# A change to a kernel

A Trainium2 kernel in raw Bass. Each change is traced through the code before it is run; then its result is given, and at the end why.

## The inputs

The reference program's inputs, by name, type and shape:

~~~text
x: float32 [32, 128, 256]
ctx_1024: float32 [32, 128, 256]
mask_BxS2_bf1: bool [32, 128]
L0_attn_w_ln1: float32 [256]
L0_attn_w_ln2: float32 [256]
L0_attn_W_qkvz: float32 [256, 3072]
L0_attn_W_ba: float32 [256, 16]
L0_attn_conv_w: float32 [2048, 4]
L0_attn_dt_bias: float32 [8]
L0_attn_A_log: float32 [8]
L0_attn_gate_norm_w: float32 [128]
L0_attn_W_out: float32 [1024, 256]
L0_attn_W_router: float32 [256, 8]
L0_attn_W_gate_e: float32 [8, 256, 128]
L0_attn_W_up_e: float32 [8, 256, 128]
L0_attn_W_down_e: float32 [8, 128, 256]
L0_xattn_Wq: float32 [256, 256]
L0_xattn_bq: float32 [256]
L0_xattn_Wk: float32 [256, 256]
L0_xattn_bk: float32 [256]
L0_xattn_Wv: float32 [256, 256]
L0_xattn_bv: float32 [256]
L0_xattn_Wo: float32 [256, 256]
L0_xattn_bo: float32 [256]
L0_ffn_col_emb: float32 [16, 256]
L0_ffn_gate_w1: float32 [256, 128]
L0_ffn_gate_b1: float32 [128]
L0_ffn_gate_w2: float32 [128, 16]
L0_ffn_gate_b2: float32 [16]
L0_ffn_W_cols: float32 [16, 256, 64]
L0_ffn_b_cols: float32 [16, 64]
L0_ffn_proj_w: float32 [1024, 256]
L0_ffn_proj_b: float32 [256]
L0_ffn_ln_g: float32 [256]
L0_ffn_ln_b: float32 [256]
~~~

## The kernel

This version passes the check below. Parts that the changes do not touch are left out, as marked.

~~~python
from contextlib import ExitStack
import numpy as np
import concourse.bass as bass
import concourse.mybir as mybir
F32 = mybir.dt.float32
BF16 = mybir.dt.bfloat16
U8 = mybir.dt.uint8
U32 = mybir.dt.uint32
ALU = mybir.AluOpType
ACT = mybir.ActivationFunctionType
AX_X = mybir.AxisListType.X
P = 128
D = 256
KC = D // P
HK, HV = 4, 8
DK = 128
QK_BLOCKS = 2 * HK
CONV_BLOCKS = QK_BLOCKS + HV
TAPS = 4
CONV_DIM = CONV_BLOCKS * P
NEXP = 8
NH, HD = 16, 16
NCOL = 16
# ... lines 24 to 28 left out
FILL = 1e8 * HD ** 0.5
# ... lines 30 to 36 left out
CONST_COLS = _at
# ... lines 38 to 57 left out
def spread():
    return ((np.arange(NCOL)[:, None] == np.arange(8 * P)[None, :] // 64) * 1.0).astype(np.float32)
class Signal:
    def __init__(self, ctx, nc, name, per=1):
        self.sem = ctx.enter_context(nc.semaphore(name))
        self.per = per
    def __call__(self, n, c=None):
        c = self.per if c is None else c
        return (self.sem, n * self.per if c == self.per else n * self.per - (self.per - c))
# ... lines 67 to 89 stand in the diff
          wc_d, bc_d, wp_d, bp_d, lng_d, lnb_d, out_d):
    B = x_d.shape[0]
    with ExitStack() as ctx:
        def sb(name, shape, dt=F32):
            return ctx.enter_context(nc.sbuf_tensor(name, shape, dt))
        def sig(name, per=1):
            return Signal(ctx, nc, name, per)
        const = sb("const", [P, CONST_COLS])
        wqkvz = sb("wqkvz", [P, KC, CONV_DIM + HV * P])
        wba = sb("wba", [P, KC, 2 * HV])
        convw = sb("convw", [P, CONV_BLOCKS, TAPS])
        ln12 = sb("ln12", [P, 2, KC])
        lnrow = sb("lnrow", [P, 2 * KC, P])
        dtb = sb("dtb", [P, HV])
        negA = sb("negA", [P, HV])
        gnw = sb("gnw", [P, 1])
        wout = sb("wout", [P, HV, D])
        wr = sb("wr", [P, KC, NEXP])
        wg = sb("wg", [P, KC, NEXP * P])
        wu = sb("wu", [P, KC, NEXP * P])
        wd = sb("wd", [P, NEXP, D])
        wq = sb("wq", [P, KC, 2 * P])
        wk = sb("wk", [P, KC, 2 * P])
        wv = sb("wv", [P, KC, D])
        wo = sb("wo", [P, 2, D])
        bq = sb("bq", [P, 2])
        bk = sb("bk", [P, 2])
        rows = sb("rows", [P, 5, D])
        BV, BO, BP, LG, LB = range(5)
        ce_stat = sb("ce_stat", [NCOL, 4])
        cenT = sb("cenT", [P, KC, NCOL])
        w1 = sb("w1", [P, KC, P])
        b1 = sb("b1", [P, 1])
        w2 = sb("w2", [P, NCOL])
        b2 = sb("b2", [P, NCOL])
        wc = sb("wc", [P, KC, NCOL * 64])
        bc = sb("bc", [P, 8])
        wp = sb("wp", [P, 8, D])
        ident_bf = sb("ident_bf", [P, P], BF16)
        below_bf = sb("below_bf", [P, 4 * P], BF16)
        spread_bf = sb("spread_bf", [P, 8 * P], BF16)
        ones = sb("ones", [P, 32])
        nhalf = sb("nhalf", [P, NCOL])
# ... lines 133 to 136 left out
        xin = sb("xin", [P, D])
        xres = sb("xres", [P, D])
        junk_a = sb("junk_a", [P, D])
# ... lines 140 to 172 left out
        core = u
# ... lines 174 to 183 left out
        junk_b = junk_a
# ... lines 185 to 212 left out
        spread_in = flat[0:NCOL, 0:8, :].rearrange("p a f -> p (a f)")
# ... lines 214 to 221 left out
        lg = sb("lg", [P, 8, NCOL])
        LBIAS, LTANH, LSIG, LOGIT, LTE, LNUM, LDEN, LEXP = range(8)
        lrec = sb("lrec", [P, NCOL])
# ... lines 225 to 228 left out
        wT = sb("wT", [P, P], BF16)
        y3p = sb("y3p", [P, D])
        y3 = sb("y3", [P, D])
# ... lines 232 to 238 stand in the diff
        GROUPS = ((3, HK), (0, 0), (2, 2 * HK), (1, 3 * HK))
        A_LEVEL = (A[0], A[3])
        TOP, BOT = slice(0, 64), slice(64, P)
# ... lines 242 to 248 stand in the diff
        prep = sig("prep")
        filled = sig("filled")
        ce_sumsq, alog_exp, ce_rnorm, cen_ok = sig("ce_sumsq"), sig("alog_exp"), sig("ce_rnorm", 2), sig("cen_ok")
        ce_ps = sig("ce_ps")
        x_loaded, c_loaded, m_loaded = sig("x_loaded", 16), sig("c_loaded", 16), sig("m_loaded", 16)
        stored = sig("stored", 16)
        pe_passed, dve_passed, pool_passed = sig("pe_passed"), sig("dve_passed"), sig("pool_passed")
        x_sumsq, x_rstd, x_res, x_norm = sig("x_sumsq"), sig("x_rstd", 2), sig("x_res"), sig("x_norm")
# ... lines 257 to 285 left out
        sum_ps, pv_ps, rsum_ok, ao_ok, xo_ps = sig("sum_ps"), sig("pv_ps"), sig("rsum_ok"), sig("ao_ok"), sig("xo_ps")
        y2b_ok, rx_ok, y2T_ps, y2T_ok = sig("y2b_ok", 2), sig("rx_ok", 3), sig("y2T_ps"), sig("y2T_ok")
        hg_ps, hT_ok, c_ps, gc_ok, lg_ps = sig("hg_ps"), sig("hT_ok"), sig("c_ps", 2), sig("gc_ok", 2), sig("lg_ps")
# ... lines 289 to 296 stand in the diff
                   (rows[:, LB, :], lnb_d.partition_broadcast(P)), (b2[:, :], b2_d.partition_broadcast(P))]
        dense_wo = [(wo[32 * j + HD * c:32 * j + HD * c + HD, :, :], wo_d[32 * j:32 * j + HD, c:4:2, :])
# ... lines 299 to 310 stand in the diff
            return ap.unsqueeze(2).to_broadcast([ap.shape[0], ap.shape[1], n])
        block = ctx.enter_context(nc.Block())
        def run(steps, order, engine, before_b):
            plan = [(step.partition("@")[0], int(step.partition("@")[2] or dict(a=0, b=1, c=2)[step[0]])) for step in order]
            assert sorted(steps) == sorted(name for name, _ in plan)
# ... lines 316 to 323 left out
        def _(sp):
            def load_x(n):
                if not first(n):
                    sp.wait_ge(*x_norm(n - 1))
                    sp.wait_ge(*x_res(n - 1))
                sp.dma_start(xin[:, :], x_d[n - 1, :, :]).then_inc(x_loaded.sem, 16)
            def load_ctx(n):
                if not first(n):
                    sp.wait_ge(*cT_ps(n - 1))
                    sp.wait_ge(*madj_ok(n - 1))
                sp.dma_start(cin[:, :], ctx_d[n - 1, :, :]).then_inc(c_loaded.sem, 16)
                sp.dma_start(m_u8[:, :], mask_d[n - 1, :, :].broadcast_to([P, P])).then_inc(m_loaded.sem, 16)
            def store(n):
# ... lines 337 to 342 stand in the diff
                part = slice(512 * g, 512 * g + 512)
                sp.dma_start(wqkvz[:, :, part], wqkvz_d[:, :, part]).then_inc(wqkvz_in[g].sem, 16)
            for dst, src in loads_b:
                sp.dma_start(dst[:], src).then_inc(w_b.sem, 16)
            for dst, src in small_b + dense_wo + raw_qk:
                sp.dma_start(dst, src).then_inc(w_b.sem, 16)
            for dst, src in dense_b:
                sp.dma_start(dst, src, allow_slow_non_contiguous=True).then_inc(w_b.sem, 16)
# ... lines 351 to 362 left out
            sp.wait_ge(*stored(B))
        @block.tensor
        def _(pe):
            mm, tr = nc.tensor.matmul, nc.tensor.transpose
            def a_xT(n):
# ... lines 368 to 386 left out
            def zgate(n, half):
                if first(n):
                    pe.wait_ge(wqkvz_in[4 + half].sem, 16)
                pe.wait_ge(*tap_last(n, (8, 4)[half]))
                for c in range(KC):
                    o = CONV_DIM + 512 * half
                    last = mm(A[(0, 3)[half]][:, :], xnT[:, c, :], wqkvz[:, c, o:o + 512],
# ... lines 394 to 399 stand in the diff
                last.then_inc(ba_ps.sem, 1)
            def a_ss(n):
# ... lines 402 to 406 left out
            def a_st(n):
# ... lines 408 to 426 left out
            def a_kk(n):
# ... lines 428 to 433 left out
            def a_qk(n):
# ... lines 435 to 458 left out
            def a_pa(n):
# ... lines 460 to 464 left out
            def a_pb(n):
# ... lines 466 to 471 left out
            def a_mt(n):
# ... lines 473 to 510 left out
            def b_cT(n):
# ... lines 512 to 515 left out
            def b_v(n):
# ... lines 517 to 522 left out
            def b_x2T(n):
# ... lines 524 to 527 left out
            def b_router(n):
# ... lines 529 to 550 left out
            def b_k(n):
# ... lines 552 to 559 left out
            def b_y1T(n):
# ... lines 561 to 564 left out
            def b_q(n):
# ... lines 566 to 573 left out
            def c_s(n):
# ... lines 575 to 593 left out
            def c_R(n):
# ... lines 595 to 599 left out
            def c_pv(n):
# ... lines 601 to 608 left out
            def c_xo(n):
# ... lines 610 to 613 left out
            def c_y2T(n):
                pe.wait_ge(*c_yn(n, 1))
                for c in range(KC):
# ... lines 617 to 622 stand in the diff
                last.then_inc(hg_ps.sem, 1)
                for c in range(KC):
                    mm(Bk[1][:, 0:NCOL], y2T[:, c, :], cenT[:, c, :], start=(c == 0), stop=(c == KC - 1))
            def columns(n, half):
                for b in range(4):
                    o = (4 * half + b) * P
                    for c in range(KC):
                        last = mm(Bk[2 + half][:, b * P:(b + 1) * P], wc[:, c, o:o + P], y2T[:, c, :],
                                  start=(c == 0), stop=(c == KC - 1))
                last.then_inc(c_ps.sem, 1)
            def c_lg(n):
                pe.wait_ge(*hT_ok(n))
                mm(Bk[1][:, 32:32 + NCOL], hT[:, :], w2[:, :], start=True, stop=True).then_inc(lg_ps.sem, 1)
            def c_wT(n):
                pe.wait_ge(*lchain(n, 5))
                tr(Bk[0][:, 0:P], onehot[:, :], ident).then_inc(wT_ps.sem, 1)
            def c_spread(n):
                pe.wait_ge(*wT_ok(n))
                for half in range(2):
                    for b in range(4):
                        o = (4 * half + b) * P
                        last = mm(Bk[half][:, b * P:(b + 1) * P], spread_bf[:, o:o + P], wT[:, :], start=True, stop=True)
                    last.then_inc(wb_ps.sem, 1)
            def mix(n, half):
                pe.wait_ge(*gcw_ok(n, 1 + half))
                for b in range(4 * half, 4 * half + 4):
# ... lines 649 to 668 stand in the diff
                            ("b_dn", down), ("c_c", columns), ("c_pj", mix)):
                for half in range(2):
                    steps[f"{name}{half}"] = lambda n, f=f, half=half: f(n, half)
            for name, f in (("a_qkv", qkv), ("b_gu", gate_up), ("c_pT", prob_T)):
                for i in range(4):
                    steps[f"{name}{i}"] = lambda n, f=f, i=i: f(n, i)
            for name, count, f in (("a_la", 4, level_a), ("a_lb", 4, level_b)):
                for k in range(count):
                    for half in range(2):
                        steps[f"{name}{k}{half}"] = lambda n, f=f, k=k, half=half: f(n, k, half)
            run(steps, ORDER["pe"], pe, before_b)
        @block.scalar
        def _(act):
            fn = nc.scalar.activation
            def a_sum(n):
                act.wait_ge(*x_loaded(n))
                fn(junk_a[:, :], xin[:, :], ACT.Square, accum_out=st_a[:, 0:1]).then_inc(x_sumsq.sem, 1)
            def a_xT(n):
                act.wait_ge(*xnT_ps(n))
                fn(xnT[:, :, :], A[1][:, 0:D], ACT.Copy).then_inc(xnT_ok.sem, 1)
            def qkv(n, g):
                bank, block = GROUPS[g]
                act.wait_ge(*qkv_ps(n, g + 1))
                fn(ypad[:, block:block + 4, TAPS - 1:], quad(A[bank]), ACT.Copy).then_inc(y_ok.sem, 1)
# ... lines 693 to 696 left out
            def zgate(n, half):
# ... lines 698 to 700 left out
                fn(heads(zs, half), quad(A[(0, 3)[half]]), ACT.Silu).then_inc(zs_ok.sem, 1)
            def a_ba(n):
# ... lines 703 to 710 left out
            def a_sq(n):
# ... lines 712 to 715 left out
            def a_st(n):
                act.wait_ge(*ss_ps(n))
                fn(ssT, A[3][:, 0:2 * P].rearrange("p (e t) -> p e t", t=P), ACT.Copy).then_inc(ssT_ok.sem, 1)
            def a_ln(n):
                act.wait_ge(*gates(n, 4))
                fn(gate[:, EABS, :], gate[:, NABS, :], ACT.Exp).then_inc(eln.sem, 1)
                act.wait_ge(*eln(n, 1))
                fn(gate[:, LNP, :], gate[:, EABS, :], ACT.Ln, bias=ones[:, 0:1]).then_inc(eln.sem, 1)
            def exponents(n, half):
                act.wait_ge(*decay_ps(n, 1 + half))
                fn(heads(decay, half), quad(A[(0, 3)[half]]), ACT.Exp).then_inc(decay_ok.sem, 1)
            def a_zf(n):
# ... lines 728 to 731 left out
            def a_zo(n):
# ... lines 733 to 737 left out
            def a_mt(n):
                act.wait_ge(*carry_ps(n))
                fn(zfull[BOT, :, TOP], A[0][BOT, :].rearrange("p (h c) -> p h c", c=64), ACT.Copy, scale=-1.0).then_inc(carry_ok.sem, 1)
            def score_z(n, half):
                act.wait_ge(*sz_ps(n, 1 + half))
                fn(scoreT[TOP, 4 * half:4 * half + 4, :], quad(A[1 + half])[TOP, :, :], ACT.Copy).then_inc(sz_ok.sem, 1)
            def read(n, half):
                act.wait_ge(*o_ps(n, 1 + half))
                for h in range(4 * half, 4 * half + 4):
                    last = fn(junk_o[:, h, :], A[1 + half][:, (h % 4) * P:(h % 4 + 1) * P], ACT.Square,
# ... lines 748 to 753 stand in the diff
                act.wait_ge(*cT_ps(n))
                fn(cT[:, :, :], Bk[0][:, 0:D], ACT.Copy).then_inc(cT_ok.sem, 1)
            def b_sum(n):
                act.wait_ge(*h_ok(n))
                fn(junk_b[:, :], hmid[:, :], ACT.Square, accum_out=st_b[:, 0:1]).then_inc(h_sumsq.sem, 1)
            def b_x2T(n):
                act.wait_ge(*x2T_ps(n))
                fn(x2T[:, :, :], Bk[3][:, 0:D], ACT.Copy).then_inc(x2T_ok.sem, 1)
            def b_rl(n):
                act.wait_ge(*rl_ps(n))
                fn(rl[:, :], Bk[0][:, 0:NEXP], ACT.Copy).then_inc(rl_ok.sem, 1)
            def expert_silu(n, half):
                act.wait_ge(*gu_ps(n, 1 + 2 * half))
                fn(heads(sg, half), quad(Bk[(1, 3)[half]]), ACT.Silu).then_inc(sg_ok.sem, 1)
            def b_rt(n):
                act.wait_ge(*routing(n, 1))
                fn(rmix[:, 1:2], rmix[:, 0:1], ACT.Tanh, scale=0.5).then_inc(rtanh.sem, 1)
            def b_y1T(n):
                act.wait_ge(*y1T_ps(n))
                fn(y1T[:, :, :], Bk[0][:, 0:D], ACT.Copy).then_inc(y1T_ok.sem, 1)
            def b_q(n):
# ... lines 775 to 785 left out
            def prob_T(n, i):
                act.wait_ge(*probT_ps(n, 2 * i + 1))
                fn(probT[:, 2 * i, :, :], quad(Bk[2 * i]), ACT.Copy).then_inc(pTa_ok.sem, 1)
            def c_R(n):
                act.wait_ge(*sum_ps(n))
                fn(rsum, Bk[1][:, 0:D].rearrange("p (a b) -> p a b", b=P), ACT.Copy).then_inc(rsum_ok.sem, 1)
            def a_seg(n):
# ... lines 793 to 796 left out
            def c_y2T(n):
                act.wait_ge(*y2T_ps(n))
                fn(y2T[:, :, :], Bk[3][:, 0:D], ACT.Copy).then_inc(y2T_ok.sem, 1)
            def c_h(n):
                act.wait_ge(*hg_ps(n))
                fn(hT[:, :], Bk[0][:, 0:P], ACT.Gelu, bias=b1[:, 0:1]).then_inc(hT_ok.sem, 1)
            def columns(n, half):
                act.wait_ge(*c_ps(n, 1 + half))
                for b in range(4):
                    last = fn(gc[:, 4 * half + b, :], Bk[2 + half][:, b * P:(b + 1) * P], ACT.Gelu,
                              bias=bc[:, 4 * half + b:4 * half + b + 1])
                last.then_inc(gc_ok.sem, 1)
            def c_lt(n):
                act.wait_ge(*lb_ok(n))
                fn(lg[:, LTANH, :], lg[:, LBIAS, :], ACT.Tanh, scale=0.5).then_inc(ltanh.sem, 1)
            def c_te(n):
                act.wait_ge(*lchain(n, 6))
                fn(lg[:, LTE, :], lg[:, LOGIT, :], ACT.Tanh, scale=0.5, bias=lsm[:, 1:2]).then_inc(ltanh.sem, 1)
            def c_wT(n):
                act.wait_ge(*wT_ps(n))
# ... lines 817 to 828 stand in the diff
                            ("b_oT", core_T), ("b_sg", expert_silu), ("c_pT", prob_T),
                            ("c_c", columns)):
                for half in range(2):
                    steps[f"{name}{half}"] = lambda n, f=f, half=half: f(n, half)
            for name, f in (("a_qkv", qkv), ("a_mix", silu), ("c_exp", exps)):
                for i in range(4):
                    steps[f"{name}{i}"] = lambda n, f=f, i=i: f(n, i)
            run(steps, ORDER["act"], act, before_b)
        @block.vector
        def _(dve):
            tt, ts, stt = nc.vector.tensor_tensor, nc.vector.tensor_scalar, nc.vector.scalar_tensor_tensor
            def a_xn(n):
                dve.wait_ge(*x_rstd(n))
                dve.wait_ge(*x_loaded(n))
                stt(xn[:, :], xin[:, :], st_a[:, 2:3], lnrow[:, 0:KC, :].rearrange("p c q -> p (c q)"), ALU.mult, ALU.mult).then_inc(x_norm.sem, 1)
            def taps(n, g, k):
                if k == 0:
                    dve.wait_ge(*y_ok(n, g + 1))
                for b in range(4):
# ... lines 848 to 852 left out
                    stt(acc[:, c, :], ypad[:, c, k:k + P], convw[:, c, k:k + 1], acc[:, c, :],
                        ALU.mult, ALU.add).then_inc(conv.sem, 1)
            def a_ss(n):
                dve.wait_ge(*st_ps(n))
                ts(sse[:, :].rearrange("p (q e) -> p q e", e=2),
                   A[3][:, 2 * P:4 * P].rearrange("p (e q r) -> p q e r", q=4, r=32)[:, :, :, 0], EPS_RMS, None, ALU.add).then_inc(sse_ok.sem, 1)
# ... lines 859 to 869 left out
            def a_lower(n):
# ... lines 871 to 873 left out
            def a_score(n):
                dve.wait_ge(*qk_ps(n))
                times_decay(scoreT, A[2]).then_inc(score_ok.sem, 1)
            def a_init(n):
# ... lines 878 to 905 left out
            def a_pa(n):
# ... lines 907 to 909 left out
            def a_low(n):
# ... lines 911 to 918 left out
            def b_hid(n):
# ... lines 920 to 930 left out
            def b_v(n):
# ... lines 932 to 937 left out
            def b_x2(n):
                dve.wait_ge(*h_rstd(n))
                stt(x2[:, :], hmid[:, :], st_b[:, 2:3], lnrow[:, KC:2 * KC, :].rearrange("p c q -> p (c q)"), ALU.mult, ALU.mult).then_inc(x2_ok.sem, 1)
            def b_top(n):
# ... lines 942 to 964 left out
            def b_k(n):
# ... lines 966 to 971 left out
            def b_y1(n):
# ... lines 973 to 982 left out
            def c_rec(n):
# ... lines 984 to 989 left out
            def c_ao(n):
# ... lines 991 to 993 left out
            def c_sum2(n):
# ... lines 995 to 999 left out
            def c_y2(n):
                normalize(n, 1, y2, y2p).then_inc(c_yn.sem, 1)
            def c_lb(n):
                dve.wait_ge(*lg_ps(n))
                tt(lg[:, LBIAS, :], Bk[1][:, 32:32 + NCOL], b2[:, :], ALU.add).then_inc(lb_ok.sem, 1)
            def c_route(n):
# ... lines 1006 to 1018 left out
            def c_weight(n):
                dve.wait_ge(*ltanh(n, 2))
                ts(lg[:, LNUM, :], lg[:, LTE, :], 1.0, None, ALU.add).then_inc(lchain.sem, 1)
                ts(lg[:, LDEN, :], lg[:, LTE, :], -1.0, 1.0, ALU.mult, ALU.add).then_inc(lchain.sem, 1)
# ... lines 1023 to 1030 left out
            def gated(n, half):
                dve.wait_ge(*wb_ps(n, 1 + half))
                dve.wait_ge(*gc_ok(n, 1 + half))
                tt(heads(gcw, half), heads(gc, half), quad(Bk[half]), ALU.mult).then_inc(gcw_ok.sem, 1)
            def c_sum3(n):
# ... lines 1036 to 1038 left out
                stt(y3p[:, :], Bk[2][:, 0:D], lsm[:, 3:4], y2pb[:, :], ALU.mult, ALU.add).then_inc(c_ysum.sem, 1)
                dve.wait_ge(*c_ysum(n, 2))
                stats(n, 2, y3p)
            def c_y3(n):
                normalize(n, 2, y3, y3p).then_inc(c_yn.sem, 1)
                dve.wait_ge(*c_yn(n, 2))
                tt(y3g[:, :], y3[:, :], rows[:, LG, :], ALU.mult).then_inc(y3_ok.sem, 1)
                dve.wait_ge(*y3_ok(n, 1))
                tt(y4[:, :], y3g[:, :], y2lb[:, :], ALU.add).then_inc(y3_ok.sem, 1)
                dve.wait_ge(*y3_ok(n, 2))
                stats(n, 3, y4)
            def c_y4(n):
# ... lines 1051 to 1078 stand in the diff
            for name, f in (("a_u", values), ("a_core", core_), ("b_act", routed), ("b_ys", weighted), ("c_pT", prob_T),
                            ("c_gc", gated)):
                for half in range(2):
                    steps[f"{name}{half}"] = lambda n, f=f, half=half: f(n, half)
            for name, f in (("c_max", smaxes),):
                for i in range(4):
                    steps[f"{name}{i}"] = lambda n, f=f, i=i: f(n, i)
# ... lines 1086 to 1094 left out
        def _(pool):
            tt, ts = nc.gpsimd.tensor_tensor, nc.gpsimd.tensor_scalar
            def power(out, base):
                return tt(out, base, nhalf[:, 0:base.shape[-1]], ALU.pow)
            def a_x(n):
                pool.wait_ge(*x_loaded(n))
                pool.wait_ge(*x_sumsq(n)).then_inc(pool_passed.sem, 1)
                ts(st_a[:, 1:2], st_a[:, 0:1], 1.0 / D, EPS_RMS, ALU.mult, ALU.add).then_inc(x_rstd.sem, 1)
                pool.wait_ge(*x_rstd(n, 1))
                power(st_a[:, 2:3], st_a[:, 1:2]).then_inc(x_rstd.sem, 1)
# ... lines 1105 to 1111 stand in the diff
                pool.wait_ge(*gates(n, 1)).then_inc(pool_passed.sem, 1)
                ts(gate[:, SPM, :], gate[:, ADT, :], 0.0, 0.0, ALU.max, ALU.add).then_inc(gates.sem, 1)
                ts(gate[:, MINA, :], gate[:, ADT, :], 0.0, 0.0, ALU.min, ALU.add).then_inc(gates.sem, 1)
                pool.wait_ge(*gates(n, 3))
                tt(gate[:, NABS, :], gate[:, MINA, :], gate[:, SPM, :], ALU.subtract).then_inc(gates.sem, 1)
                pool.wait_ge(*tb_ok(n)).then_inc(pool_passed.sem, 1)
                ts(gate[:, BETA, :], gate[:, TB, :], 0.5, 0.5, ALU.mult, ALU.add).then_inc(gates.sem, 1)
            def pairs(ap):
                return ap.rearrange("p (a b) -> p a b", b=HV // HK)
            def a_sc(n):
# ... lines 1122 to 1126 left out
                tt(pairs(krb[:, :]), pairs(gate[:, BETA, :]), rk, ALU.mult).then_inc(kscale.sem, 1)
                pool.wait_ge(*kscale(n, 1))
                tt(pairs(ckk[:, :]), pairs(krb[:, :]), rk, ALU.mult).then_inc(kscale.sem, 1)
                tt(pairs(irk[:, :]), cols(sse[:, HK:2 * HK], HV // HK), rk, ALU.mult).then_inc(kscale.sem, 1)
                pool.wait_ge(*kscale(n, 2)).then_inc(pool_passed.sem, 1)
                scale = cols(ckk[:, :], BLK)
                tt(eyec[:, :, :], con("eye_blocks").unsqueeze(1).to_broadcast([P, HV, BLK]), scale, ALU.mult)\
                    .then_inc(kscale.sem, 1)
                tt(pairc[:, :, :], con("level1").unsqueeze(1).to_broadcast([P, HV, BLK]), scale, ALU.mult)\
                    .then_inc(kscale.sem, 1)
            def a_g(n):
# ... lines 1138 to 1143 stand in the diff
                    last = ts(gseg[:, h, :], con("upto"), gate[:, G, h:h + 1], None, ALU.mult)
                last.then_inc(gseg_ok.sem, 1)
            def a_rq(n):
                ts(ostat[:, RQS, 0:HK], rqk[:, 0:HK], DK ** -0.5, 0.0, ALU.mult, ALU.add).then_inc(o_scale.sem, 1)
                pool.wait_ge(*o_scale(n, 1))
                rq = cols(ostat[:, RQS, 0:HK], HV // HK)
                tt(pairs(ostat[:, RQ2, :]), rq, rq, ALU.mult).then_inc(o_scale.sem, 1)
            def out_scale(n, half):
                h, done = slice(4 * half, 4 * half + 4), 2 + 4 * half
                pool.wait_ge(*o_scale(n, done))
                pool.wait_ge(*o_sumsq(n, 1 + half))
                tt(ostat[:, OM, h], ostat[:, OSS, h], ostat[:, RQ2, h], ALU.mult).then_inc(o_scale.sem, 1)
                pool.wait_ge(*o_scale(n, done + 1)).then_inc(pool_passed.sem, 1)
                ts(ostat[:, OV, h], ostat[:, OM, h], 1.0 / P, EPS_RMS, ALU.mult, ALU.add).then_inc(o_scale.sem, 1)
                pool.wait_ge(*o_scale(n, done + 2))
                power(ostat[:, OP, h], ostat[:, OV, h]).then_inc(o_scale.sem, 1)
                pool.wait_ge(*o_scale(n, done + 3))
                tt(pairs(ostat[:, OSC, h]), pairs(ostat[:, OP, h]), cols(ostat[:, RQS, 2 * half:2 * half + 2], 2),
                   ALU.mult).then_inc(o_scale.sem, 1)
            def b_xh(n):
                pool.wait_ge(*h_ok(n))
                tt(xh[:, :], hmid[:, :], xres[:, :], ALU.add).then_inc(xh_ok.sem, 1)
            def b_mask(n):
# ... lines 1167 to 1169 left out
                for c in range(2):
                    ts(madj[:, c, :], m_u8[:, :], con("parity")[:, c:c + 1], None, ALU.mult).then_inc(madj_ok.sem, 1)
                ts(fill_bf[:, :], m_u8[:, :], FILL, -FILL, ALU.mult, ALU.add).then_inc(madj_ok.sem, 1)
            def b_rs(n):
                pool.wait_ge(*h_sumsq(n)).then_inc(pool_passed.sem, 1)
                ts(st_b[:, 1:2], st_b[:, 0:1], 1.0 / D, EPS_RMS, ALU.mult, ALU.add).then_inc(h_rstd.sem, 1)
                pool.wait_ge(*h_rstd(n, 1))
                power(st_b[:, 2:3], st_b[:, 1:2]).then_inc(h_rstd.sem, 1)
            def b_rd(n):
                pool.wait_ge(*top_ok(n))
                tt(rmix[:, 0:1], top8[:, 0:1], top8[:, 1:2], ALU.subtract).then_inc(routing.sem, 1)
            def b_rt(n):
# ... lines 1182 to 1189 left out
                tt(route[:, :], r12[:, 0, :], r12[:, 1, :], ALU.add).then_inc(routing.sem, 1)
            def rstd(n, k):
                stat, done, base = (c_bn, c_rstd, 2 * k - 2) if k else (ln_bn, ln_rstd, 0)
                pool.wait_ge(*stat(n, base + 2)).then_inc(pool_passed.sem, 1)
                ts(lnv[:, k, 0:1], mv[:, k, 1:2], 1.0, EPS_LN, ALU.mult, ALU.add).then_inc(done.sem, 1)
                pool.wait_ge(*done(n, base + 1))
                power(lnv[:, k, 1:2], lnv[:, k, 0:1]).then_inc(done.sem, 1)
            def b_y1b(n):
                pool.wait_ge(*yn(n))
                tt(y1b[:, :], y1[:, :], rows[:, BO, :], ALU.add).then_inc(y1b_ok.sem, 1)
            def c_rx(n):
                pool.wait_ge(*c_rstd(n, 2)).then_inc(pool_passed.sem, 1)
                ts(rx[:, 0:1], mv[:, 1, 1:2], lnv[:, 1, 1:2], lnv[:, 1, 1:2], ALU.mult, ALU.mult).then_inc(rx_ok.sem, 1)
                pool.wait_ge(*rx_ok(n, 1)).then_inc(pool_passed.sem, 1)
                ts(rx[:, 1:2], rx[:, 0:1], float(D), 1e-24, ALU.mult, ALU.max).then_inc(rx_ok.sem, 1)
                pool.wait_ge(*rx_ok(n, 2))
                power(rx[:, 2:3], rx[:, 1:2]).then_inc(rx_ok.sem, 1)
            def c_y2b(n):
                pool.wait_ge(*c_yn(n, 1))
                for out, row in ((y2pb, BP), (y2lb, LB)):
                    tt(out[:, :], y2[:, :], rows[:, row, :], ALU.add).then_inc(y2b_ok.sem, 1)
            def c_sig(n):
                pool.wait_ge(*ltanh(n, 1)).then_inc(pool_passed.sem, 1)
                ts(lg[:, LSIG, :], lg[:, LTANH, :], 0.5, 0.5, ALU.mult, ALU.add).then_inc(lsig.sem, 1)
            nc.gpsimd.memset(nhalf[:, :], -0.5).then_inc(filled.sem, 1)
            nc.gpsimd.memset(ones[:, :], 1.0).then_inc(filled.sem, 1)
            nc.gpsimd.memset(ypad[:, :, 0:TAPS - 1], 0.0).then_inc(filled.sem, 1)
            nc.gpsimd.memset(zfull[:, :, :], 0.0).then_inc(filled.sem, 1)
            nc.gpsimd.memset(vpad[:, :, :], 0.0).then_inc(filled.sem, 1)
# ... lines 1219 to 1239 stand in the diff
                steps[name] = lambda n, k=k: rstd(n, k)
            run(steps, ORDER["pool"], pool, before_b)
def kernel(**inputs):
    import concourse.bacc as bacc
    from concourse.bass_utils import run_bass_kernel_spmd
    a = {k.split("_", 2)[2] if k.startswith("L0") else k: np.asarray(v) for k, v in inputs.items()}
# ... lines 1246 to 1261 left out
    arrays = dict(
        x=a["x"], ctx=a["ctx_1024"], mask=a["mask_BxS2_bf1"].astype(np.uint8)[:, None, :], const=constants(), spread=spread(),
        wqkvz=rows_first(a["W_qkvz"]), wba=rows_first(a["W_ba"]),
        convw=a["conv_w"].reshape(CONV_BLOCKS, P, TAPS).transpose(1, 0, 2),
        ln12=np.stack([a["w_ln1"].reshape(KC, P).T, a["w_ln2"].reshape(KC, P).T], 1),
        dt=a["dt_bias"], alog=a["A_log"], gnw=a["gate_norm_w"][:, None], wout=rows_first(a["W_out"]),
        wr=rows_first(a["W_router"]), wg=experts(a["W_gate_e"]), wu=experts(a["W_up_e"]),
        wd=a["W_down_e"].transpose(1, 0, 2),
        wq=head_rows(a["Wq"]), wk=head_rows(a["Wk"]), wv=rows_first(a["Wv"].T), wo=rows_first(padded_heads(a["Wo"].T)),
        bq=head_bias(a["bq"], 1.0), bk=head_bias(a["bk"], FILL), bv=a["bv"], bo=a["bo"],
        ce=a["col_emb"], w1=rows_first(a["gate_w1"]), b1=a["gate_b1"][:, None], w2=a["gate_w2"], b2=a["gate_b2"],
        wc=experts(a["W_cols"]), bc=a["b_cols"].reshape(8, P).T, wp=rows_first(a["proj_w"]), bp=a["proj_b"],
# ... lines 1274 to 1284 left out
~~~

## The check

Each version is built for the chip and then run in the instruction-level simulator with its race detector on. The run must end, and the outputs must be finite and agree with the reference within bounds. A version can fail by a data race, a semaphore race, a deadlock, NaN or inf, wrong values, a read of memory that it has not written, or a refusal by the build. The simulator fills memory that was never written with NaN and refuses most reads of bytes that still belong to an earlier tile.

## Change 1, to the kernel above

~~~diff
--- before.py
+++ after.py
@@ -67,23 +67,23 @@
 def first(n):
     return isinstance(n, int) and n == 1
 ORDER = dict(
-    pe="a_lb10@1 b_gu0@2 b_gu1@2 a_lb11@1 a_la20@1 b_gu2@2 b_gu3@2 b_dn0@2 a_lb20@1 a_la21@1 a_xT b_dn1@2 "
-       "a_qk@1 a_lb21@1 a_la30@1 b_k@2 a_ba a_la31@1 a_lb30@1 a_lb31@1 b_y1T@2 a_pa@1 b_q@2 a_pb@1 c_s "
-       "a_mt@1 a_vT1@1 a_qkv0 a_sz0@1 a_sz1@1 c_pT0 a_o0@1 c_pT1 a_qkv1 c_pT2 a_o1@1 c_pT3 a_z1 c_R c_pv "
-       "a_z0 c_xo a_qkv2 a_qkv3 c_y2T a_ss c_h a_st c_c0 c_lg c_c1 a_dec0 c_wT a_kk c_spread a_dec1 c_pj0 "
-       "b_oT0 b_oT1 c_pj1 b_w0 b_w1 a_la00 a_la01 b_cT a_lb00 a_lb01 a_vT0 b_v b_x2T a_la10 a_la11 b_router".split(),
-    act="b_sum@2 b_cT@2 b_x2T@2 b_rl@2 a_sum b_rt@2 b_sg0@2 a_mix3@1 b_sg1@2 a_xT b_y1T@2 a_zf@1 b_q@2 a_ba "
-       "a_zo@1 c_exp0 a_mt@1 c_exp1 c_exp2 a_sz0@1 a_qkv0 c_exp3 a_sz1@1 a_o0@1 a_qkv1 a_o1@1 c_pT1 c_pT0 "
-       "c_R a_ln a_mix0 a_z1 a_mix1 a_z0 a_sq a_qkv2 c_y2T a_st c_h a_qkv3 c_lt a_seg c_c0 c_te c_wT c_c1 "
+    pe="a_lb10@1 b_gu0@2 b_gu1@2 a_lb11@1 a_la20@1 b_gu2@2 b_gu3@2 b_dn0@2 a_lb20@1 a_la21@1 a_xT b_dn1@2 a_qk@1 "
+       "a_lb21@1 a_la30@1 b_k@2 a_ba a_la31@1 a_lb30@1 a_lb31@1 b_y1T@2 w_cen@1 a_pa@1 b_q@2 a_pb@1 c_s a_mt@1 "
+       "a_vT1@1 a_qkv0 a_sz0@1 a_sz1@1 c_pT0 a_o0@1 c_pT1 a_qkv1 c_pT2 a_o1@1 c_pT3 a_z1 c_R c_pv a_z0 c_xo "
+       "a_qkv2 a_qkv3 c_y2T a_ss c_h a_st c_c0 c_lg c_c1 a_dec0 c_wT a_kk c_spread a_dec1 c_pj0 b_oT0 b_oT1 c_pj1 "
+       "b_w0 b_w1 a_la00 a_la01 b_cT a_lb00 a_lb01 a_vT0 b_v b_x2T a_la10 a_la11 b_router".split(),
+    act="w_cen@1 b_sum@2 b_cT@2 b_x2T@2 b_rl@2 a_sum w_gate@0 b_rt@2 b_sg0@2 a_mix3@1 b_sg1@2 a_xT b_y1T@2 a_zf@1 "
+       "b_q@2 a_ba a_zo@1 c_exp0 a_mt@1 c_exp1 c_exp2 a_sz0@1 a_qkv0 c_exp3 a_sz1@1 a_o0@1 a_qkv1 a_o1@1 c_pT1 "
+       "c_pT0 c_R a_ln a_mix0 a_z1 a_mix1 a_z0 a_sq a_qkv2 c_y2T a_st c_h a_qkv3 c_lt a_seg c_c0 c_te c_wT c_c1 "
        "a_dec0 a_dec1 b_oT0 b_oT1 a_mix2".split(),
-    dve="a_lb10@1 a_u0@1 a_conv32@1 b_act0@2 a_lb11@1 a_la20@1 b_act1@2 a_xn b_ys0@2 a_la21@1 a_lb20@1 "
-       "b_ys1@2 a_lb21@1 a_la30@1 a_la31@1 b_y1@2 a_lb30@1 a_lb31@1 b_k@2 a_pa@1 a_score@1 c_max0 c_max1 "
-       "a_low@1 c_max2 a_u1@1 c_max3 a_conv00 a_conv01 c_pT0 a_conv02 c_rec a_conv10 c_pT1 a_conv11 "
-       "a_core0@1 c_ao a_core1@1 a_conv12 c_sum2 c_y2 a_conv20 a_ss a_conv21 c_lb a_conv22 c_route c_y4@3 "
-       "a_conv30 c_gc0 c_weight c_gc1 a_lower a_init c_sum3 b_hid a_la00 a_la01 c_y3 b_x2 a_lb00 a_lb01 "
-       "a_la10 a_conv31 b_v a_la11 b_top".split(),
-    pool="b_rd@2 a_xr@1 a_x b_rt@2 b_ln0@2 b_mask@2 a_ga b_y1b@2 a_osc0@1 a_osc1@1 c_ln1 a_g c_rx c_sig c_y2b "
-       "a_sc c_ln2 b_rs c_ln3 a_rq b_xh".split(),
+    dve="w_spread@1 a_lb10@1 a_u0@1 a_conv32@1 b_act0@2 a_lb11@1 a_la20@1 b_act1@2 a_xn w_gate@0 b_ys0@2 a_la21@1 "
+       "a_lb20@1 b_ys1@2 a_lb21@1 a_la30@1 a_la31@1 b_y1@2 a_lb30@1 a_lb31@1 b_k@2 w_cen@1 a_pa@1 a_score@1 "
+       "c_max0 c_max1 a_low@1 c_max2 w_cenT@1 a_u1@1 c_max3 a_conv00 a_conv01 c_pT0 a_conv02 c_rec a_conv10 c_pT1 "
+       "a_conv11 a_core0@1 w_out@1 c_ao a_core1@1 a_conv12 c_sum2 c_y2 a_conv20 a_ss a_conv21 c_lb a_conv22 "
+       "c_route c_y4@3 a_conv30 c_gc0 c_weight c_gc1 a_lower a_init c_sum3 b_hid a_la00 a_la01 c_y3 b_x2 a_lb00 "
+       "a_lb01 a_la10 a_conv31 b_v a_la11 b_top".split(),
+    pool="b_rd@2 a_xr@1 w_cen@1 a_x w_res@0 b_rt@2 b_ln0@2 b_mask@2 a_ga b_y1b@2 a_osc0@1 a_osc1@1 c_ln1 a_g c_rx "
+       "c_sig c_y2b a_sc c_ln2 b_rs c_ln3 a_rq w_pack@1 b_xh".split(),
 )
 def build(nc, x_d, ctx_d, mask_d, const_d, spread_d, wqkvz_d, wba_d, convw_d, ln12_d, dt_d, alog_d, gnw_d, wout_d,
           wr_d, wg_d, wu_d, wd_d, wq_d, wk_d, wv_d, wo_d, bq_d, bk_d, bv_d, bo_d, ce_d, w1_d, b1_d, w2_d, b2_d,
@@ -232,7 +232,7 @@
         y3g = x2
         y4 = sb("y4", [P, D])
         yout = sb("yout", [P, D])
-        ce, ce_junk, cen = yout[0:NCOL, :], junk_b[0:NCOL, :], y4[0:NCOL, :]
+        ce, cen = yout[0:NCOL, :], y4[0:NCOL, :]
         A = [ctx.enter_context(nc.psum_tensor(f"bank_a{i}", [P, 512], F32)) for i in range(4)]
         Bk = [ctx.enter_context(nc.psum_tensor(f"bank_b{i}", [P, 512], F32)) for i in range(4)]
         DOWN = (1, 1, 2, 2, 3, 3, 0, 0)
@@ -242,7 +242,7 @@
         PAIRS = ((slice(0, BLK), slice(BLK, 2 * BLK)), (slice(2 * BLK, 3 * BLK), slice(3 * BLK, P)))
         def quad(bank):
             return bank[:, :].rearrange("p (a b) -> p a b", b=P)
-        w_a, w_b = sig("weights_a"), sig("weights_b")
+        w_0, w_a, w_b = sig("weights_0"), sig("weights_a"), sig("weights_b")
         packed = sig("packed", 8)
         wqkvz_in = [sig(f"wqkvz_in{g}") for g in range(6)]
         wout_ok = sig("wout_ok")
@@ -289,8 +289,9 @@
         lb_ok, ltanh, lsig, lchain = sig("lb_ok"), sig("ltanh", 2), sig("lsig"), sig("lchain", 11)
         wT_ps, wT_ok, wb_ps, gcw_ok, pj_ps = sig("wT_ps"), sig("wT_ok"), sig("wb_ps", 2), sig("gcw_ok", 2), sig("pj_ps")
         y3_ok, y_out = sig("y3_ok", 2), sig("y_out")
-        loads_a = [(const[:, :], const_d), (ce, ce_d), (spread_in, spread_d), (wba[:, :, :], wba_d), (convw[:, :, :], convw_d), (ln12[:, :, :], ln12_d)]
-        loads_b = [(wout, wout_d), (gnw, gnw_d), (wr, wr_d), (wg, wg_d), (wu, wu_d), (wd, wd_d), (wv, wv_d), (w1, w1_d), (w2, w2_d), (wc, wc_d), (bc, bc_d), (wp, wp_d), (b1, b1_d)]
+        loads_0 = [(const[:, :], const_d), (ln12[:, :, :], ln12_d)]
+        loads_a = [(wba[:, :, :], wba_d), (convw[:, :, :], convw_d)]
+        loads_b = [(ce, ce_d), (spread_in, spread_d), (wout, wout_d), (gnw, gnw_d), (wr, wr_d), (wg, wg_d), (wu, wu_d), (wd, wd_d), (wv, wv_d), (w1, w1_d), (w2, w2_d), (wc, wc_d), (bc, bc_d), (wp, wp_d), (b1, b1_d)]
         small_a = [(dtb[:, :], dt_d.partition_broadcast(P)), (negA[:, :], alog_d.partition_broadcast(P))]
         small_b = [(rows[:, BV, :], bv_d.partition_broadcast(P)), (rows[:, BO, :], bo_d.partition_broadcast(P)),
                    (rows[:, BP, :], bp_d.partition_broadcast(P)), (rows[:, LG, :], lng_d.partition_broadcast(P)),
@@ -299,12 +300,13 @@
                     for j in range(4) for c in range(2)]
         raw = probT[:, :, :, :].rearrange("p a b f -> p (a b f)").rearrange("p (w k f) -> p w k f", w=2, k=KC)
         raw_qk = [(raw[:, i, :, :], w_d) for i, w_d in enumerate((wq_d, wk_d))]
-        dense_b = [(b[32 * j + HD * c:32 * j + HD * c + HD, o:o + 1], b_d[32 * j:32 * j + HD, 2 * o + c:2 * o + c + 1])
-                   for b, b_d in ((bq, bq_d), (bk, bk_d)) for j in range(4) for o in range(2) for c in range(2)]
+        dense_b = [(b[32 * j + HD * c:32 * j + HD * c + HD, :], b_d[32 * j:32 * j + HD, c:4:2])
+                   for b, b_d in ((bq, bq_d), (bk, bk_d)) for j in range(4) for c in range(2)]
+        W_0 = 16 * len(loads_0)
         W_A = 16 * (len(loads_a) + len(small_a))
         W_B = 16 * (len(loads_b) + len(small_b) + len(dense_wo) + len(raw_qk) + len(dense_b))
         FILLS = 7
-        PREP = 8
+        CASTS, PREP = 3, 8
         def heads(t, half):
             return t[:, 4 * half:4 * half + 4, :]
         def cols(ap, n):
@@ -337,6 +339,8 @@
                 sp.wait_ge(*y_out(n))
                 sp.dma_start(out_d[n - 1, :, :], yout[:, :]).then_inc(stored.sem, 16)
             load_x(1)
+            for dst, src in loads_0:
+                sp.dma_start(dst, src).then_inc(w_0.sem, 16)
             for dst, src in loads_a + small_a:
                 sp.dma_start(dst, src).then_inc(w_a.sem, 16)
             for g in (1, 0, 2, 3, 4, 5):
@@ -394,6 +398,8 @@
                               start=(c == 0), stop=(c == KC - 1))
                 last.then_inc(z_ps.sem, 1)
             def a_ba(n):
+                if first(n):
+                    pe.wait_ge(w_a.sem, W_A)
                 pe.wait_ge(*xnT_ok(n))
                 for c in range(KC):
                     last = mm(A[1][:, D:D + 2 * HV], xnT[:, c, :], wba[:, c, :], start=(c == 0), stop=(c == KC - 1))
@@ -617,6 +623,8 @@
                     last = tr(Bk[3][:, c * P:(c + 1) * P], y2[:, c * P:(c + 1) * P], ident)
                 last.then_inc(y2T_ps.sem, 1)
             def c_h(n):
+                if first(n):
+                    pe.wait_ge(prep.sem, PREP)
                 pe.wait_ge(*y2T_ok(n))
                 for c in range(KC):
                     last = mm(Bk[0][:, 0:P], w1[:, c, :], y2T[:, c, :], start=(c == 0), stop=(c == KC - 1))
@@ -649,20 +657,22 @@
                     last = mm(Bk[2][:, 0:D], gcw[:, b, :], wp[:, b, :], start=(b == 0), stop=(b == 7))
                 if half == 1:
                     last.then_inc(pj_ps.sem, 1)
-            pe.wait_ge(w_a.sem, W_A)
+            pe.wait_ge(w_0.sem, W_0)
             pe.wait_ge(filled.sem, FILLS)
             pe.wait_ge(cen_ok.sem, 1)
             for i in range(2 * KC):
                 last = mm(Bk[2][:, i * P:(i + 1) * P], ln_wide[:, i, :], ident, start=True, stop=True)
             last.then_inc(ce_ps.sem, 1)
-            pe.wait_ge(cen_ok.sem, 2)
-            for c in range(KC):
-                last = tr(Bk[1][:, c * P:c * P + NCOL], cen[:, c * P:(c + 1) * P], const[0:NCOL, 0:NCOL])
-            last.then_inc(ce_ps.sem, 1)
-            pe.wait_ge(prep.sem, PREP)
+            pe.wait_ge(prep.sem, CASTS + 1)
+            def w_cen(n):
+                if first(n):
+                    pe.wait_ge(cen_ok.sem, 2)
+                    for c in range(KC):
+                        last = tr(Bk[1][:, c * P:c * P + NCOL], cen[:, c * P:(c + 1) * P], const[0:NCOL, 0:NCOL])
+                    last.then_inc(ce_ps.sem, 1)
             def before_b():
                 pe.wait_ge(w_b.sem, W_B)
-            steps = dict(a_xT=a_xT, a_ba=a_ba, a_ss=a_ss, a_st=a_st, a_kk=a_kk, a_qk=a_qk, a_pa=a_pa, a_pb=a_pb, a_mt=a_mt, b_cT=b_cT, b_v=b_v, b_x2T=b_x2T,
+            steps = dict(w_cen=w_cen, a_xT=a_xT, a_ba=a_ba, a_ss=a_ss, a_st=a_st, a_kk=a_kk, a_qk=a_qk, a_pa=a_pa, a_pb=a_pb, a_mt=a_mt, b_cT=b_cT, b_v=b_v, b_x2T=b_x2T,
                          b_router=b_router, b_k=b_k, b_y1T=b_y1T, b_q=b_q, c_s=c_s, c_R=c_R, c_pv=c_pv, c_xo=c_xo, c_y2T=c_y2T, c_h=c_h,
                          c_lg=c_lg, c_wT=c_wT, c_spread=c_spread)
             for name, f in (("a_z", zgate), ("a_vT", values), ("a_dec", exponents), ("a_sz", score_z), ("a_o", read), ("b_oT", core_T), ("b_w", project),
@@ -748,6 +758,8 @@
                               accum_out=ostat[:, OSS, h:h + 1])
                 last.then_inc(o_sumsq.sem, 1)
             def core_T(n, half):
+                if first(n):
+                    act.wait_ge(prep.sem, CASTS + 3)
                 act.wait_ge(*coreT_ps(n, 1 + half))
                 fn(heads(coreT, half), quad(Bk[half]), ACT.Copy).then_inc(coreT_ok.sem, 1)
             def b_cT(n):
@@ -817,12 +829,16 @@
                 fn(wT[:, :], Bk[0][:, 0:P], ACT.Copy).then_inc(wT_ok.sem, 1)
             def before_b():
                 act.wait_ge(w_b.sem, W_B)
-            act.wait_ge(w_a.sem, W_A)
-            fn(ce_junk[:, :], ce[:, :], ACT.Square, accum_out=ce_stat[:, 0:1]).then_inc(ce_sumsq.sem, 1)
-            fn(negA[:, :], negA[:, :], ACT.Exp).then_inc(alog_exp.sem, 1)
+            def w_gate(n):
+                if first(n):
+                    act.wait_ge(w_0.sem, W_0)
+                    act.wait_ge(w_a.sem, W_A)
+                    fn(negA[:, :], negA[:, :], ACT.Exp).then_inc(alog_exp.sem, 1)
+            def w_cen(n):
+                if first(n):
+                    fn(cen[:, :], ce[:, :], ACT.Square, accum_out=ce_stat[:, 0:1]).then_inc(ce_sumsq.sem, 1)
             act.wait_ge(filled.sem, FILLS)
-            act.wait_ge(prep.sem, PREP)
-            steps = dict(a_sum=a_sum, a_xT=a_xT, a_ba=a_ba, a_sq=a_sq, a_st=a_st, a_ln=a_ln, a_zf=a_zf, a_zo=a_zo, a_mt=a_mt, a_seg=a_seg, c_R=c_R, b_cT=b_cT,
+            steps = dict(w_gate=w_gate, w_cen=w_cen, a_sum=a_sum, a_xT=a_xT, a_ba=a_ba, a_sq=a_sq, a_st=a_st, a_ln=a_ln, a_zf=a_zf, a_zo=a_zo, a_mt=a_mt, a_seg=a_seg, c_R=c_R, b_cT=b_cT,
                          b_sum=b_sum, b_x2T=b_x2T, b_rl=b_rl, b_rt=b_rt, b_y1T=b_y1T, b_q=b_q, c_y2T=c_y2T, c_h=c_h,
                          c_lt=c_lt, c_te=c_te, c_wT=c_wT)
             for name, f in (("a_z", zgate), ("a_dec", exponents), ("a_sz", score_z), ("a_o", read),
@@ -1051,28 +1067,38 @@
                 if not first(n):
                     dve.wait_ge(*stored(n - 1))
                 normalize(n, 3, yout, y4).then_inc(y_out.sem, 1)
-            dve.wait_ge(w_a.sem, W_A)
+            dve.wait_ge(w_0.sem, W_0)
             dve.wait_ge(filled.sem, FILLS)
             ts(ln_wide, ln12[:, :, :].rearrange("p i c -> p (i c)").unsqueeze(2).to_broadcast([P, 2 * KC, P]), 1.0, None,
                ALU.add).then_inc(cen_ok.sem, 1)
             nc.vector.tensor_copy(ident_bf[:, :], ident).then_inc(prep.sem, 1)
             nc.vector.tensor_copy(row0_bf[:, :], con("row0").to_broadcast([P, P])).then_inc(prep.sem, 1)
             nc.vector.tensor_copy(quad(below_bf), con("below").unsqueeze(1).to_broadcast([P, 4, P])).then_inc(prep.sem, 1)
-            nc.vector.tensor_copy(spread_bf[0:NCOL, :], spread_in).then_inc(prep.sem, 1)
             dve.wait_ge(ce_ps.sem, 1)
             nc.vector.tensor_copy(lnrow[:, :, :], quad(Bk[2])).then_inc(prep.sem, 1)
-            dve.wait_ge(alog_exp.sem, 1)
-            ts(negA[:, :], negA[:, :], -1.0, None, ALU.mult).then_inc(prep.sem, 1)
-            dve.wait_ge(ce_rnorm.sem, 2)
-            ts(cen[:, :], ce[:, :], ce_stat[:, 2:3], None, ALU.mult).then_inc(cen_ok.sem, 1)
-            dve.wait_ge(ce_ps.sem, 2)
-            for c in range(KC):
-                nc.vector.tensor_copy(cenT[:, c, :], Bk[1][:, c * P:c * P + NCOL]).then_inc(prep.sem, 1)
-            dve.wait_ge(prep.sem, PREP)
+            dve.wait_ge(prep.sem, CASTS + 1)
+            def w_gate(n):
+                if first(n):
+                    dve.wait_ge(alog_exp.sem, 1)
+                    ts(negA[:, :], negA[:, :], -1.0, None, ALU.mult).then_inc(prep.sem, 1)
+            def w_spread(n):
+                if first(n):
+                    nc.vector.tensor_copy(spread_bf[0:NCOL, :], spread_in).then_inc(prep.sem, 1)
+            def w_cen(n):
+                if first(n):
+                    dve.wait_ge(ce_rnorm.sem, 2)
+                    ts(cen[:, :], ce[:, :], ce_stat[:, 2:3], None, ALU.mult).then_inc(cen_ok.sem, 1)
+            def w_cenT(n):
+                if first(n):
+                    dve.wait_ge(ce_ps.sem, 2)
+                    for c in range(KC):
+                        nc.vector.tensor_copy(cenT[:, c, :], Bk[1][:, c * P:c * P + NCOL]).then_inc(prep.sem, 1)
+            def w_out(n):
+                if first(n):
+                    ts(wout[:, :, :], wout[:, :, :], gnw[:, 0:1], None, ALU.mult).then_inc(wout_ok.sem, 1)
             def before_b():
                 dve.wait_ge(w_b.sem, W_B)
-                ts(wout[:, :, :], wout[:, :, :], gnw[:, 0:1], None, ALU.mult).then_inc(wout_ok.sem, 1)
-            steps = dict(a_xn=a_xn, a_ss=a_ss, a_lower=a_lower, a_score=a_score, a_init=a_init, a_pa=a_pa, a_low=a_low, b_hid=b_hid, c_rec=c_rec, b_v=b_v,
+            steps = dict(w_gate=w_gate, w_spread=w_spread, w_cen=w_cen, w_cenT=w_cenT, w_out=w_out, a_xn=a_xn, a_ss=a_ss, a_lower=a_lower, a_score=a_score, a_init=a_init, a_pa=a_pa, a_low=a_low, b_hid=b_hid, c_rec=c_rec, b_v=b_v,
                          b_x2=b_x2, b_top=b_top, b_k=b_k, b_y1=b_y1, c_ao=c_ao, c_sum2=c_sum2,
                          c_y2=c_y2, c_lb=c_lb, c_route=c_route, c_weight=c_weight, c_sum3=c_sum3, c_y3=c_y3,
                          c_y4=c_y4)
@@ -1105,7 +1131,8 @@
             def a_xr(n):
                 if not first(n):
                     pool.wait_ge(*xh_ok(n - 1)).then_inc(pool_passed.sem, 1)
-                ts(xres[:, :], xin[:, :], 1.0, 0.0, ALU.mult, ALU.add).then_inc(x_res.sem, 1)
+                if not first(n):
+                    ts(xres[:, :], xin[:, :], 1.0, 0.0, ALU.mult, ALU.add).then_inc(x_res.sem, 1)
             def a_ga(n):
                 pool.wait_ge(*ba_ok(n))
                 tt(gate[:, ADT, :], ba[:, HV:2 * HV], dtb[:, :], ALU.add).then_inc(gates.sem, 1)
@@ -1138,6 +1165,8 @@
                 pool.wait_ge(*eln(n))
                 tt(gate[:, SP, :], gate[:, SPM, :], gate[:, LNP, :], ALU.add).then_inc(gates.sem, 1)
                 pool.wait_ge(*gates(n, 6))
+                if first(n):
+                    pool.wait_ge(prep.sem, CASTS + 2)
                 tt(gate[:, G, :], gate[:, SP, :], negA[:, :], ALU.mult).then_inc(gates.sem, 1)
                 pool.wait_ge(*gates(n, 7)).then_inc(pool_passed.sem, 1)
                 for h in range(4):
@@ -1219,21 +1248,28 @@
             nc.gpsimd.memset(spread_bf[:, :], 0.0).then_inc(filled.sem, 1)
             nc.gpsimd.memset(onehot[:, :], 0.0).then_inc(filled.sem, 1)
             pool.wait_ge(filled.sem, FILLS)
-            pool.wait_ge(w_a.sem, W_A)
-            pool.wait_ge(ce_sumsq.sem, 1)
-            ts(ce_stat[:, 1:2], ce_stat[:, 0:1], 1.0, 1e-24, ALU.mult, ALU.max).then_inc(ce_rnorm.sem, 1)
-            pool.wait_ge(ce_rnorm.sem, 1)
-            tt(ce_stat[:, 2:3], ce_stat[:, 1:2], nhalf[0:NCOL, 0:1], ALU.pow).then_inc(ce_rnorm.sem, 1)
-            pool.wait_ge(prep.sem, PREP)
+            def w_res(n):
+                if first(n):
+                    ts(xres[:, :], xin[:, :], 1.0, 0.0, ALU.mult, ALU.add).then_inc(x_res.sem, 1)
+                    pool.wait_ge(w_0.sem, W_0)
+                    pool.wait_ge(w_a.sem, W_A)
+            def w_cen(n):
+                if first(n):
+                    pool.wait_ge(ce_sumsq.sem, 1)
+                    ts(ce_stat[:, 1:2], ce_stat[:, 0:1], 1.0, 1e-24, ALU.mult, ALU.max).then_inc(ce_rnorm.sem, 1)
+                    pool.wait_ge(ce_rnorm.sem, 1)
+                    tt(ce_stat[:, 2:3], ce_stat[:, 1:2], nhalf[0:NCOL, 0:1], ALU.pow).then_inc(ce_rnorm.sem, 1)
+            def w_pack(n):
+                if first(n):
+                    for i, w in enumerate((wq, wk)):
+                        for o in range(2):
+                            for c in range(2):
+                                dense = w[:, :, P * o:P * o + P].rearrange("p k (j c d) -> p k j c d", j=4, c=2)[:, :, :, c, :]
+                                padded = raw[:, i, :, P * (2 * o + c):P * (2 * o + c) + P].rearrange("p k (j t) -> p k j t", j=4)[:, :, :, 0:HD]
+                                ts(dense, padded, 1.0, 0.0, ALU.mult, ALU.add).then_inc(packed.sem, 1)
             def before_b():
                 pool.wait_ge(w_b.sem, W_B)
-                for i, w in enumerate((wq, wk)):
-                    for o in range(2):
-                        for c in range(2):
-                            dense = w[:, :, P * o:P * o + P].rearrange("p k (j c d) -> p k j c d", j=4, c=2)[:, :, :, c, :]
-                            padded = raw[:, i, :, P * (2 * o + c):P * (2 * o + c) + P].rearrange("p k (j t) -> p k j t", j=4)[:, :, :, 0:HD]
-                            ts(dense, padded, 1.0, 0.0, ALU.mult, ALU.add).then_inc(packed.sem, 1)
-            steps = dict(a_x=a_x, a_ga=a_ga, a_sc=a_sc, a_g=a_g, a_rq=a_rq, a_osc0=lambda n: out_scale(n, 0),
+            steps = dict(w_res=w_res, w_cen=w_cen, w_pack=w_pack, a_x=a_x, a_ga=a_ga, a_sc=a_sc, a_g=a_g, a_rq=a_rq, a_osc0=lambda n: out_scale(n, 0),
                          a_osc1=lambda n: out_scale(n, 1), a_xr=a_xr, b_xh=b_xh, b_mask=b_mask, b_rs=b_rs, b_rd=b_rd,
                          b_rt=b_rt, b_y1b=b_y1b, c_rx=c_rx, c_y2b=c_y2b, c_sig=c_sig)
             for k, name in enumerate(("b_ln0", "c_ln1", "c_ln2", "c_ln3")):
~~~

### Trace

1. Hunks in order.
- ORDER: adds w_cen, w_gate, w_spread, w_cenT, w_out, w_res, w_pack; the old steps keep their order.
- `ce_junk` is removed.
- New semaphore `w_0`; `const` and `ln12` load on it; `ce` and `spread_in` move from `w_a` to `w_b`.
- `dense_b`: 16 DMAs of two columns instead of 32 of one. W_0 = 32, W_A = 64, CASTS = 3, PREP = 8.
- SP issues `loads_0`.
- PE: a_ba waits `w_a`; c_h waits prep ≥ 8; the prologue waits `w_0` and prep ≥ 4; the cen transposes into Bk[1] become w_cen@1.
- ACT: core_T waits prep ≥ 6; Exp of negA becomes w_gate@0; the Square becomes w_cen@1 and writes `cen`; the prologue waits on `w_a` and prep are removed.
- DVE: the prologue waits `w_0` and prep ≥ 4; five w_ steps; the wout scaling leaves before_b.
- Pool: the first xres copy moves to w_res@0; a_g waits prep ≥ 5; w_cen and w_pack become steps; the prologue waits on `w_a` and prep are removed.

2. Trips. The body of `run` is left out (lines 316 to 323). The printed plan gives each step a lag. With lag k a step works on n = trip − k. SP's before-b loads and the old position of before_b put it ahead of the lag-1 steps of n = 1. ACT w_cen and DVE w_spread, w_cen and w_out read `w_b` data with no wait of their own. Their cover is before_b, whose position cannot be checked from the printed lines. So trip 0 holds lag-0 steps of n = 1. Trip 1 holds lag-1 steps of n = 1 and lag-0 steps of n = 2. On middle and last trips every w_ step emits nothing.

3. The prep count. All increments come from DVE: ident_bf 1, row0_bf 2, below_bf 3, lnrow 4, w_gate (trip 0) 5, w_spread (first in trip 1) 6, w_cenT 7 and 8. The total is 8 = PREP. The Trainium skill, page "PSUM — Partial Sum Buffer", states that the Vector queue is strict FIFO and that an increment attached to an engine instruction fires on its completion. Each count therefore names one instruction: 4 is lnrow, 5 is negA, 6 is spread_bf, 8 is both cenT halves. The waits match their readers: Pool a_g reads negA after 5, PE c_h reads cenT after 8.

4. Is the wait for 6 reachable? ACT core_T(1) is b_oT0, lag 1, near the end of trip 1, and w_spread heads DVE's trip 1. No cycle. It orders the write of `coreT` after the read of `spread_in`. Whether other aliases of `flat` exist is left out. The load into `spread_in` is now issued late, on `w_b`. Any trip-0 user of `flat[0:16, 0:8]` would collide with it, and those lines are not printed.

5. The cen chain, trip 1. ACT Square (first step) → ce_sumsq 1 → Pool w_cen → ce_rnorm 2 → DVE w_cen → cen_ok 2 → PE w_cen → ce_ps 2 → DVE w_cenT. The two writes of `cen` (the ACT junk, then the DVE product) are ordered through ce_sumsq and ce_rnorm. Could DVE block on Pool while Pool blocks on DVE? Pool w_cen follows only a_xr(1), which now emits nothing. Could PE block DVE? DVE steps before w_cen need PE up to a_lb31, which precedes PE w_cen. DVE w_cenT needs PE w_cen, which precedes a_pa. The chain ends.

6. Bk[1] and the aliases. PE w_cen writes Bk[1] in trip 1 and DVE reads it in w_cenT. The next printed PE writes of Bk[1] for n = 1 (gate_up) come in trip 2, after b_router(1), b_x2T(1) and x2_ok from DVE b_x2, which follows w_cenT in DVE's queue. `y4` and `yout` are next written by c_y3(1) and c_y4(1), on DVE two or more trips later, behind PE waits. These close.

7. xres and x_res. x_res counts: w_res(1) gives 1 in trip 0; a_xr@1 gives n for n ≥ 2, as before. w_res follows a_x(1), which waits `x_loaded(1)`, so xin has landed. `load_x(2)` still waits `x_res(1)`. a_xr(2) waits `xh_ok(1)`. The counts agree.

8. Removed `w_a` waits. DVE taps read `convw` in trip 0 after DVE w_gate, which waits alog_exp 1; ACT raises that after `act.wait_ge(w_a.sem, W_A)`. PE a_ba has its own wait. Pool a_ga reads `dtb` after w_res has waited `w_a`. ACT reads const after w_gate's `w_0` wait; only a_sum comes earlier and reads xin. Each wait is for the full total of its semaphore.

9. Removed prep wait on Pool: who orders Pool after DVE's prologue? Pool's a_x needs nothing from it, and a_sc and a_g read const under `w_0`. `spread_bf` is zeroed by Pool and written by DVE after `filled` ≥ 7. PE c_spread(1) reads it after c_h(1) waited prep ≥ 8. ACT lost its prep wait too; its printed trip-0 operands come through semaphores of PE, Pool, the loads and ACT itself.

10. w_pack and `raw`. `raw` aliases `probT`. The pack now sits late in Pool's trip 1. probT is first written by c_pT(1) in trip 2, which depends on c_s(1), and so on b_q(1) and b_k(1). Those read wq and wk; their bodies are left out, and `packed` (8 increments) is unchanged as a count. b_k and b_q are lag 2, so the later pack forms no cycle.

11. w_out. DVE scales wout mid trip 1, after a_core0; PE b_w0(1) comes near the end of trip 1. Its `wout_ok` wait is left out. The DVE steps ahead of w_out need only earlier PE steps, so no cycle arises.

12. `dense_b`. Source `c:4:2` picks columns c and c+2, which are 2o+c for o = 0, 1; the destination is [16, 2]. The values are the same. The last dimension is strided, and the DMA carries `allow_slow_non_contiguous=True`. W_B is computed from the list lengths: loads_b +2, dense_b −16. `dst[:]` on the access patterns `ce` and `spread_in` is plain slicing, as in `ce[:, :]`.

13. `ln_wide`, written by DVE and read by PE in the prologue, aliases lines that are left out. PE's read completes before ce_ps 1, and DVE's wait on it precedes prep 4, which PE awaits. ACT and Pool now start earlier, writing junk_a and xres without that wait; an alias with `ln_wide` cannot be shown.

14. Weighing. The printed lines show no certain fault. The prep counts are unambiguous, every removed wait has a replacement, and no cycle forms. The riskiest printed access is the `convw` read on DVE, closed by `dve.wait_ge(alog_exp.sem, 1)` behind ACT's `w_a` wait. The remaining risk is a data race through the unprinted aliases of `flat` or `ln_wide`. The forecast is a pass, with a data race as the likeliest alternative.

Verdict before the run: it passes the check (chance of passing: 57 in 100).

### Result

The version passed the check. It also gave the right result on a Trainium2 chip.

## Why change 1 passed

A near version failed with a data race:

~~~text
RaceCondition: Single-core race (core 0)
WRITE(junk_a) without proper synchronization with prior op WRITE(junk_a) which is Activation instruction #41, but this WRITE is only synchronized with Activation instructions through #37.
Prior Instruction I-21343 : ACT Activation wait:S[weights_b]>=752 out=[dt.float32@junk_a_set:[[256, 16], [1, 256]], dt.float32@ce_stat_set:[[4, 16], [1, 1]]] in=[dt.float32@yout_set:[[256, 16], [1, 256]], 0, 1, 0] func=ActivationFunctionType.Square  update:S[ce_sumsq]++1
[cut]
~~~

From that version to this one:

~~~diff
--- before.py
+++ after.py
@@ -233,5 +233,5 @@
         y4 = sb("y4", [P, D])
         yout = sb("yout", [P, D])
-        ce, ce_junk, cen = yout[0:NCOL, :], junk_b[0:NCOL, :], y4[0:NCOL, :]
+        ce, cen = yout[0:NCOL, :], y4[0:NCOL, :]
         A = [ctx.enter_context(nc.psum_tensor(f"bank_a{i}", [P, 512], F32)) for i in range(4)]
         Bk = [ctx.enter_context(nc.psum_tensor(f"bank_b{i}", [P, 512], F32)) for i in range(4)]
@@ -837,5 +837,5 @@
             def w_cen(n):
                 if first(n):
-                    fn(ce_junk[:, :], ce[:, :], ACT.Square, accum_out=ce_stat[:, 0:1]).then_inc(ce_sumsq.sem, 1)
+                    fn(cen[:, :], ce[:, :], ACT.Square, accum_out=ce_stat[:, 0:1]).then_inc(ce_sumsq.sem, 1)
             act.wait_ge(filled.sem, FILLS)
             steps = dict(w_gate=w_gate, w_cen=w_cen, a_sum=a_sum, a_xT=a_xT, a_ba=a_ba, a_sq=a_sq, a_st=a_st, a_ln=a_ln, a_zf=a_zf, a_zo=a_zo, a_mt=a_mt, a_seg=a_seg, c_R=c_R, b_cT=b_cT,
~~~

The change holds at the Square that ACT's `w_cen` now issues in the middle of the stream. The Square needs a dump for its elementwise output. In the near version the dump was `ce_junk`, partitions 0 to 15 of `junk_b`, and `junk_b = junk_a`.

The message names that Square, I-21343 (`update:S[ce_sumsq]++1`, Activation #41), as the prior write. The later write to `junk_a` was synchronized only through #37. The message is cut before it names the later writer, which is likely `a_sum` for n = 2. In ACT's order only lag-2 steps, which have no work in trip 1, stand between the two, and it waits only `x_loaded(n)`, whose load waits `x_norm(1)` and `x_res(1)`, neither behind `ce_sumsq`.

The printed writers of `junk_a` are all on ACT, so the message gives the rule: queue order on ACT does not order two writes for the race detector, and a semaphore chain or an explicit drain must. Both writes are discarded junk, and harm on a chip is not run.

The original kernel also wrote `ce_junk`. There `act.wait_ge(prep.sem, PREP)` followed, behind `ce_ps` 2, `cen_ok` 2, `ce_rnorm` 2 and `ce_sumsq` 1. The change removes that wait.

The line that keeps this version right is `fn(cen[:, :], ce[:, :], ACT.Square, ...)`. The next writer of `cen` is DVE's `ts(cen[:, :], ...)` after `dve.wait_ge(ce_rnorm.sem, 2)`, and Pool raises `ce_rnorm` only after `pool.wait_ge(ce_sumsq.sem, 1)`.

The trace in hindsight. Step 5 decided it by ordering both writes of `cen`. Step 14 ranked `convw` riskiest and never asked why `ce_junk` went.

- Step 2, "n = trip − k": its own numbering gives trip − k + 1.
- Step 6, next Bk[1] writes "come in trip 2": `b_oT1` has lag 1 and ACT's `core_T` reads `Bk[half]`, so PE fills Bk[1] in trip 1. Its cover is left out, likely DVE's `a_core1` after `w_cenT`.
- Step 6, "two or more trips later": `c_y3(1)` is one trip later, `c_y4(1)` two.

Steps 2, 4, 10, 11 and 13 rested on left-out lines; the race-free run settles them for the simulator. The near message shows `weights_b>=752` (47 × 16) on the Square, confirming `before_b`'s cover on ACT.

To carry over. When a prologue instruction moves into the steady stream and the wait after it goes, resolve its outputs through aliases, junk outputs included, and find the semaphore chain or explicit drain that orders the next write of those bytes, also on the same engine (matmuls and transposes on PE apart).
